# A change to a kernel

A Trainium2 kernel in Tile for eight cores. Each change is traced through the code before it is run; then its result is given, and at the end why.

## The inputs

From the reference program:

~~~python
kernel_name = 'mk_prb_d1_jaxref_r4_6cadab'
~~~

The reference program's inputs, by name, type and shape, before any split over the cores:

~~~text
L0_attn_x: bfloat16 [4, 1024, 512]
L0_attn_Wq_down: bfloat16 [512, 192]
L0_attn_q_norm_w: bfloat16 [192]
L0_attn_Wq_up: bfloat16 [192, 2048]
L0_attn_Wq_pe: bfloat16 [192, 1024]
L0_attn_Wkv_down: bfloat16 [512, 128]
L0_attn_kv_norm_w: bfloat16 [128]
L0_attn_Wkv_up: bfloat16 [128, 2048]
L0_attn_Wk_pe: bfloat16 [512, 64]
L0_attn_k_pe_norm_w: bfloat16 [64]
L0_attn_Wo: bfloat16 [2048, 512]
L0_ffn_weight: bfloat16 [512, 512]
L0_ffn_rram_variation: bfloat16 [512, 512]
~~~

## The kernel

This version passes the check below. Lines that stand in the diff are not repeated here, as marked.

~~~python
import ml_dtypes
# ... lines 2 to 112 stand in the diff
            else:
                nc.scalar.activation(o, i, AF.Copy, scale=scale)
        def dve_copy(o, i, scale=None):
            if scale is None:
                nc.vector.tensor_copy(o, i)
            else:
                nc.vector.tensor_scalar(o, i, scale, None, ALU.mult)
        cnt = [0]
# ... lines 121 to 302 stand in the diff
            else:
                P = pdg[dgc[0] % NDG]
# ... lines 305 to 319 stand in the diff
            for e in range(2):
                pv4 = po[e][:, 0:258].rearrange("p (b c) -> p b c", c=129)
                r = r_all[:, j, 4 * g + 2 * e:4 * g + 2 * e + 2]
                nc.vector.reciprocal(r, pv4[:, :, 128])
                nc.vector.tensor_tensor(on[:, 2 * e:2 * e + 2, :], pv4[:, :, 0:128], r.unsqueeze(2).to_broadcast([128, 2, 128]), ALU.mult)
            return on
        def otrans(on):
            pt = psG.tile([128, 4, 128], BF16, name="pt", tag="g")
            for hh in range(4):
                nc.tensor.transpose(pt[:, hh, :], on[:, hh, :], ident[:])
            oT = ap_.tile([128, 4, 128], BF16, name="oT", tag="oT", bufs=4)
            ev(oT[:], pt[:])
# ... lines 332 to 360 stand in the diff
        pend = []
# ... lines 362 to 384 stand in the diff
                jj, gg, onn = pend.pop(0)
                oT = otrans(onn)
                if gg == 0:
                    pms[jj] = psG.tile([128, 512], F32, name="pm", tag="g")
                oproj(jj, gg, oT, pms[jj])
                if gg == 3:
                    finish(jj, pms.pop(jj))
~~~

## The check

Each version is built for the chip and then run in the instruction-level simulator with its race detector on. The run must end, and the outputs must be finite and agree with the reference within bounds. A version can fail by a data race, a semaphore race, a deadlock, NaN or inf, wrong values, a read of memory that it has not written, or a refusal by the build. The simulator fills memory that was never written with NaN and refuses most reads of bytes that still belong to an earlier tile. Tile gives a tile its slot at its first write; tiles of one tag take their slots in the order in which the code first writes them, while other ready work may be reordered; a deadlock over slots is found when the kernel is built.

## Change 1, to the kernel above

~~~diff
--- before.py
+++ after.py
@@ -2,111 +2,131 @@
 import numpy as np
 import concourse.bass as bass
 from concourse import mybir
+from concourse.libnrt import PhysicalAddress, get_dma_mask_from_physical, logical_to_physical_core_id
 F32 = mybir.dt.float32
 BF16 = mybir.dt.bfloat16
 AF = mybir.ActivationFunctionType
 ALU = mybir.AluOpType
+POOL = mybir.EngineType.Pool
 T = 1024
 D = 512
 H = 16
 SCALE = (128 + 64) ** (-0.5)
 def input_shard_spec():
-    return {"L0_attn_x": (("core_a", "core_b"), None, None)}
+    all8 = ("core_a", "core_b", "hbm")
+    return {
+        "L0_attn_x": (("core_a", "core_b"), None, None),
+        "L0_attn_Wq_up": (None, all8),
+        "L0_attn_Wo": (all8, None),
+        "L0_ffn_weight": (all8, None),
+        "L0_ffn_rram_variation": (all8, None),
+    }
 def _tables():
     inv = (1.0 / np.float32(10000.0) ** (np.arange(0, 64, 2, dtype=np.float32) / np.float32(64))).astype(np.float32)
     pos = np.arange(T, dtype=np.float32)
     fr = np.outer(pos, inv).astype(np.float32)
     emb = np.concatenate([fr, fr], axis=-1)
     cos, sin = np.cos(emb).astype(np.float32), np.sin(emb).astype(np.float32)
-    cosn = cos.reshape(8, 128, 64).transpose(1, 0, 2)
     sgn = np.concatenate([-np.ones(32), np.ones(32)]).astype(np.float32)
-    sinn = (sin * sgn).reshape(8, 128, 64).transpose(1, 0, 2)
-    nat = np.concatenate([cosn.reshape(128, 512), sinn.reshape(128, 512)], axis=1).astype(np.float32)
+    nat = np.zeros((2, 128, 2, 4, 64), np.float32)
     csq = np.zeros((2, 128, 512), np.float32)
-    mask = np.zeros((2, 128, 64), np.float32)
+    mask = np.zeros((2, 128, 2, 64), np.float32)
     for h in range(2):
         p = np.array([256 * j + 128 * b + 64 * h + r for j in range(4) for b in range(2) for r in range(64)])
         csq[h, :64] = cos[p].T
         csq[h, 64:] = sin[p].T
-        mask[h] = (np.arange(128)[:, None] <= np.arange(64)[None, :] + 64 * h).astype(np.float32)
-    return nat.astype(ml_dtypes.bfloat16), csq, mask.astype(ml_dtypes.bfloat16), np.eye(128).astype(ml_dtypes.bfloat16)
+        nat[h, :, 0] = cos[p].reshape(4, 128, 64).transpose(1, 0, 2)
+        nat[h, :, 1] = (sin * sgn)[p].reshape(4, 128, 64).transpose(1, 0, 2)
+        tri = (np.arange(64)[:, None] <= np.arange(64)[None, :]).astype(np.float32)
+        for b in range(2):
+            mask[h, 64 * b:64 * b + 64, b] = tri
+            mask[h, 64 * (1 - b):64 * (1 - b) + 64, b] = float(h)
+    bf = ml_dtypes.bfloat16
+    return nat.reshape(2, 128, 512), csq, mask.reshape(2, 128, 128).astype(bf), np.eye(128).astype(bf)
+def route(arm, rank):
+    lg = arm.logical - arm.logical % 8 + rank
+    phys = logical_to_physical_core_id(lg, arm.node_id_4, trn_type="TRN2")
+    pa = PhysicalAddress.from_phys(phys)
+    return pa, get_dma_mask_from_physical(int(arm) % 128, phys)
+def engines(mask, first, n):
+    es = [e for e in range(16) if mask >> e & 1]
+    return sum(1 << e for e in es[first:first + n])
 def kernel(tc, ins, outs):
+    from contextlib import ExitStack
     nc = tc.nc
-    x = ins["L0_attn_x"]
     out = outs[0]
     nat_np, csq_np, mask_np, id_np = _tables()
-    nat_d = nc.inline_tensor(nat_np, name="rope_nat")
+    nat_d = nc.inline_tensor(nat_np, name="rope_keys")
     csq_d = nc.inline_tensor(csq_np, name="rope_own")
     mask_d = nc.inline_tensor(mask_np, name="cmask")
     id_d = nc.inline_tensor(id_np, name="ident")
-    half = nc.sync.partition_id() % 2
     nc.scalar.preload_act_table_set("natural_log_exp_and_others")
-    from contextlib import ExitStack
     with ExitStack() as es:
         cp = es.enter_context(tc.sbuf_pool(name="const", bufs=1))
         ep = es.enter_context(tc.sbuf_pool(name="early", bufs=1))
         ap_ = es.enter_context(tc.sbuf_pool(name="attn", bufs=1))
         psS = es.enter_context(tc.psum_pool(name="psS", bufs=2))
         psG = es.enter_context(tc.psum_pool(name="psG", bufs=4))
-        xnat = ep.tile([128, 8, 512], BF16, name="xnat")
+        recv = cp.tile([128, 4, 256], BF16, name="recv")
+        wqaG = cp.tile([128, 8, 512], BF16, name="wqaG")
+        woG = cp.tile([128, 8, 1280], BF16, name="woG")
+        every = [cp.tile([128, 8, 512], BF16, name=f"every{j}") for j in range(4)]
+        cc = es.enter_context(tc.collective(
+            replica_groups=[list(range(8))],
+            shared_outs=[recv[:], wqaG[:], woG[:]] + [e[:] for e in every], sems=7))
+        body(nc, tc, cc, ins, out, cp, ep, ap_, psS, psG, recv, wqaG, woG, every, nat_d, csq_d, mask_d, id_d)
+def body(nc, tc, cc, ins, out, cp, ep, ap_, psS, psG, recv, wqaG, woG, every, nat_d, csq_d, mask_d, id_d):
+        s_kv, s_wqa, s_wo, *s_out = cc.sems
+        x = ins["L0_attn_x"]
+        pid = nc.sync.partition_id()
+        half = pid % 2
         xown = cp.tile([128, 4, 512], BF16, name="xown")
         wd = ep.tile([128, 4, 384], BF16, name="wd")
-        wkv = ep.tile([128, 2048], BF16, name="wkv")
-        wqup = ep.tile([128, 2, 2048], BF16, name="wqup", tag="bigw", bufs=2)
+        wkv = ep.tile([128, 2, 128], BF16, name="wkv")
+        wqup = ep.tile([128, 2, 256], BF16, name="wqup")
+        wo = ep.tile([128, 2, 512], BF16, name="wo")
+        fw = ep.tile([64, 512], BF16, name="fw")
+        fr = ep.tile([64, 512], BF16, name="fr")
         wper = ep.tile([128, 2, 16, 64], BF16, name="wper")
         wpe = cp.tile([128, 2, 16, 2, 64], BF16, name="wpe")
         ident = cp.tile([128, 128], BF16, name="ident")
-        maskt = cp.tile([128, 64], BF16, name="maskt")
+        maskt = cp.tile([128, 2, 64], BF16, name="maskt")
         csq = cp.tile([128, 512], F32, name="csq")
-        nat = ep.tile([128, 2, 8, 64], BF16, name="nat")
+        nat = ep.tile([128, 2, 4, 64], F32, name="nat")
         qnw = cp.tile([128, 2], BF16, name="qnw")
         kvw = cp.tile([128, 1], BF16, name="kvw")
         kpw = cp.tile([128, 64], BF16, name="kpw")
         qnwf = cp.tile([128, 2], F32, name="qnwf")
         kvwf = cp.tile([128, 1], F32, name="kvwf")
-        xb = x[0].rearrange("(i p) d -> p i d", p=128)
-        xo = x[0].rearrange("(j b h r) d -> b h r j d", b=2, h=2, r=64)
-        nc.gpsimd.memset(wqup[64:128, 1, :], 0.0)
+        eps = cp.tile([128, 2], F32, name="eps")
+        nc.gpsimd.memset(eps[:, 0:1], 1e-5)
+        nc.gpsimd.memset(eps[:, 1:2], 1e-6)
+        nc.vector.memset(wqup[64:128, 1, :], 0.0)
         nc.gpsimd.memset(wper[64:128, 1, :, :], 0.0)
         nc.gpsimd.memset(qnw[:], 0.0)
+        xo = x[0].rearrange("(j b h r) d -> b h r j d", b=2, h=2, r=64)
         nc.scalar.dma_start(ident[:], id_d[:, :])
-        for q in range(4):
-            nc.sync.dma_start(xnat[:, 2 * q:2 * q + 2, :], xb[:, 2 * q:2 * q + 2, :])
-            if q == 0:
-                nc.scalar.dma_start(wd[:, :, 0:128], ins["L0_attn_Wkv_down"].rearrange("(k p) n -> p k n", p=128))
-                nc.scalar.dma_start(wd[:, :, 128:192], ins["L0_attn_Wk_pe"].rearrange("(k p) n -> p k n", p=128))
-        for b2 in range(2):
-            nc.sync.dma_start(xown[64 * b2:64 * b2 + 64, :, :], xo[b2, bass.ds(half, 1)].squeeze(0))
+        nc.scalar.dma_start(wqup[:, 0, :], ins["L0_attn_Wq_up"][0:128, :])
+        nc.scalar.dma_start(wqup[0:64, 1, :], ins["L0_attn_Wq_up"][128:192, :])
+        nc.sync.dma_start(wkv[:], ins["L0_attn_Wkv_up"].rearrange("c (a r d) -> r c a d", a=2, r=8)[bass.ds(pid, 1)].squeeze(0))
+        for q in range(2):
+            for b2 in range(2):
+                nc.sync.dma_start(xown[64 * b2:64 * b2 + 64, 2 * q:2 * q + 2, :], xo[b2, bass.ds(half, 1), :, 2 * q:2 * q + 2].squeeze(0))
+        nc.scalar.dma_start(wd[:, :, 0:128], ins["L0_attn_Wkv_down"].rearrange("(k p) n -> p k n", p=128))
+        nc.scalar.dma_start(wd[:, :, 128:192], ins["L0_attn_Wk_pe"].rearrange("(k p) n -> p k n", p=128))
+        nc.scalar.dma_start(wd[:, :, 192:384], ins["L0_attn_Wq_down"].rearrange("(k p) n -> p k n", p=128))
         nc.gpsimd.dma_start(kpw[:], ins["L0_attn_k_pe_norm_w"][:].unsqueeze(0).to_broadcast([128, 64]))
-        nc.sync.dma_start(wkv[:], ins["L0_attn_Wkv_up"][:, :])
-        nc.scalar.dma_start(wd[:, :, 192:384], ins["L0_attn_Wq_down"].rearrange("(k p) n -> p k n", p=128))
         nc.gpsimd.dma_start(kvw[:], ins["L0_attn_kv_norm_w"][:].unsqueeze(1))
         nc.gpsimd.dma_start(qnw[:, 0:1], ins["L0_attn_q_norm_w"][0:128].unsqueeze(1))
         nc.gpsimd.dma_start(qnw[0:64, 1:2], ins["L0_attn_q_norm_w"][128:192].unsqueeze(1))
-        nc.sync.dma_start(nat[:], nat_d[:, :].rearrange("p (a i d) -> p a i d", a=2, d=64))
-        nc.sync.dma_start(wqup[:, 0, :], ins["L0_attn_Wq_up"][0:128, :])
-        nc.sync.dma_start(wqup[0:64, 1, :], ins["L0_attn_Wq_up"][128:192, :])
+        nc.sync.dma_start(nat[:], nat_d[bass.ds(half, 1)].squeeze(0).rearrange("p (a i d) -> p a i d", a=2, d=64))
+        nc.sync.dma_start(wo[:], ins["L0_attn_Wo"].rearrange("(h p) n -> p h n", p=128))
+        nc.sync.dma_start(fw[:], ins["L0_ffn_weight"][:, :])
+        nc.sync.dma_start(fr[:], ins["L0_ffn_rram_variation"][:, :])
         nc.sync.dma_start(wper[:, 0], ins["L0_attn_Wq_pe"][0:128, :].rearrange("p (h d) -> p h d", d=64))
         nc.sync.dma_start(wper[0:64, 1], ins["L0_attn_Wq_pe"][128:192, :].rearrange("p (h d) -> p h d", d=64))
         nc.sync.dma_start(csq[:], csq_d[bass.ds(half, 1)].squeeze(0))
-        nc.sync.dma_start(maskt[:], mask_d[bass.ds(half, 1)].squeeze(0))
-        for dd in range(2):
-            nc.gpsimd.tensor_copy(wpe[:, :, :, dd, :], wper[:])
-        wo_r = ins["L0_attn_Wo"].rearrange("(h p) n -> p h n", p=128)
-        wos = []
-        for hf in range(2):
-            w = ep.tile([128, 8, 512], BF16, name="wo", tag="bigw", bufs=2)
-            nc.sync.dma_start(w[:], wo_r[:, 8 * hf:8 * hf + 8, :])
-            wos.append(w)
-        fw = ep.tile([128, 4, 512], BF16, name="fw")
-        fr = ep.tile([128, 4, 512], BF16, name="fr")
-        nc.sync.dma_start(fw[:], ins["L0_ffn_weight"].rearrange("(k p) n -> p k n", p=128))
-        nc.sync.dma_start(fr[:], ins["L0_ffn_rram_variation"].rearrange("(k p) n -> p k n", p=128))
-        nc.vector.tensor_copy(qnwf[:], qnw[:])
-        nc.vector.tensor_copy(kvwf[:], kvw[:])
-        eps = cp.tile([128, 2], F32, name="eps")
-        nc.gpsimd.memset(eps[:, 0:1], 1e-5)
-        nc.gpsimd.memset(eps[:, 1:2], 1e-6)
+        nc.sync.dma_start(maskt[:], mask_d[bass.ds(half, 1)].squeeze(0).rearrange("p (a d) -> p a d", a=2))
         def act_copy(o, i, scale=None):
             if scale is None:
                 nc.scalar.copy(o, i)
@@ -121,182 +141,177 @@
         def ev(o, i, scale=None):
             cnt[0] += 1
             (act_copy if cnt[0] % 2 else dve_copy)(o, i, scale)
-        ckvT = cp.tile([128, 1024], BF16, name="ckvT")
-        kpeT = cp.tile([128, 1024], BF16, name="kpeT")
+        wkT = ep.tile([128, 2, 128], BF16, name="wkT")
+        wqT = ep.tile([128, 4, 128], BF16, name="wqT")
+        pt = psG.tile([128, 4, 128], BF16, name="pt", tag="g")
+        for i in range(2):
+            nc.tensor.transpose(pt[:, i, :], wkv[:, i, :], ident[:])
+        act_copy(wkT[:], pt[:, 0:2, :])
+        pt = psG.tile([128, 4, 128], BF16, name="pt", tag="g")
+        for c in range(2):
+            for i in range(2):
+                nc.tensor.transpose(pt[:, 2 * c + i, :], wqup[:, c, 128 * i:128 * i + 128], ident[:])
+        dve_copy(wqT[:], pt[:])
+        pw = psG.tile([128, 512], F32, name="pw", tag="g")
+        for i in range(4):
+            nc.tensor.matmul(pw[:, 128 * i:128 * i + 128], wqT[:, i, :], wkT[:, 0, :], start=(i == 0), stop=(i == 3))
+        wqaS = ep.tile([128, 512], BF16, name="wqaS")
+        act_copy(wqaS[:], pw[:])
+        cc.remote_dma_broadcast_einops(wqaG[:], wqaS[:], remote_sem=s_wqa, repeat="R p f -> S p R f")
+        cc.wait_inc(s_wqa, 16, acquire=[wqaG[:]])
+        ckvT = cp.tile([128, 4, 2, 128], BF16, name="ckvT")
+        kpeT = cp.tile([128, 4, 2, 128], BF16, name="kpeT")
         cqT = cp.tile([128, 2, 512], BF16, name="cqT")
-        ckv1 = cp.tile([128, 8, 130], BF16, name="ckv1")
-        kn = ep.tile([128, 8, 64], F32, name="kn")
-        nc.gpsimd.memset(ckv1[:, :, 128:130], 1.0)
-        mv = ep.tile([128, 12, 2], F32, name="mv")
-        rst = ep.tile([128, 12], F32, name="rst")
-        ss = ep.tile([128, 24], F32, name="ss")
-        nc.gpsimd.memset(ss[:], 1.0)
-        rs2 = ep.tile([128, 24], F32, name="rs2")
+        ckv1 = cp.tile([128, 4, 2, 130], BF16, name="ckv1")
+        kn = ep.tile([128, 4, 64], F32, name="kn")
+        stg = ep.tile([128, 4, 256], BF16, name="stg")
+        nc.gpsimd.memset(ckv1[:, :, :, 128:130], 1.0)
+        mv = ep.tile([128, 4, 2], F32, name="mv")
+        lt = ep.tile([128, 4], F32, name="lt")
+        rst = ep.tile([128, 4], F32, name="rst")
+        ss = ep.tile([128, 4, 3], F32, name="ss")
+        lt2 = ep.tile([128, 4, 3], F32, name="lt2")
+        rs2 = ep.tile([128, 4, 3], F32, name="rs2")
         cqn = ep.tile([128, 4, 256], BF16, name="cqn")
-        nc.gpsimd.memset(cqn[:], 0.0)
-        def ln_pair(src, t0, tag):
-            for t in (0, 1):
+        nc.gpsimd.memset(cqn[:, :, 192:256], 0.0)
+        t1 = ep.tile([128, 4, 64], F32, name="t1")
+        t2 = ep.tile([128, 4, 64], F32, name="t2")
+        kr = stg[:, :, 128:256]
+        pds = []
+        for q in range(2):
+            js = slice(2 * q, 2 * q + 2)
+            for j in (2 * q, 2 * q + 1):
                 st = ep.tile([128, 6], F32, name="st", tag="st", bufs=4)
-                nc.vector.bn_stats(st[:], src[:, t, :])
-                nc.vector.bn_aggr(mv[:, t0 + t, :], st[:])
-            lt = ep.tile([128, 2], F32, name="lt", tag="lt", bufs=4)
-            nc.scalar.activation(lt[:], mv[:, t0:t0 + 2, 1], AF.Ln, bias=eps[:, 0:1])
-            nc.scalar.activation(rst[:, t0:t0 + 2], lt[:], AF.Exp, scale=-0.5)
-        def xt_tile(src, t0):
-            xn = ep.tile([128, 512], BF16, name="xn", tag="xn", bufs=3)
-            nc.vector.tensor_scalar(xn[:], src, mv[:, t0, 0:1], rst[:, t0:t0 + 1], ALU.subtract, ALU.mult)
-            pt = psG.tile([128, 4, 128], BF16, name="pt", tag="g")
-            for k in range(4):
-                nc.tensor.transpose(pt[:, k, :], xn[:, 128 * k:128 * k + 128], ident[:])
-            xT = ep.tile([128, 4, 128], BF16, name="xT", tag="xT", bufs=3)
-            ev(xT[:], pt[:])
-            return xT
-        def rstd(dst, src, n):
-            lt = ep.tile([128, 8], F32, name="lt2", tag="lt2", bufs=4)
-            w = src.shape[-1]
-            nc.scalar.activation(lt[:, 0:w], src, AF.Ln, bias=eps[:, 1:2], scale=1.0 / n)
-            nc.scalar.activation(dst, lt[:, 0:w], AF.Exp, scale=-0.5)
-        sq = ep.tile([128, 192], BF16, name="sqj", tag="sqj", bufs=2)
-        for q in range(4):
-            ln_pair(xnat[:, 2 * q:2 * q + 2, :], 2 * q, "n")
-            pss = []
-            for t in range(2):
-                i = 2 * q + t
-                xT = xt_tile(xnat[:, i, :], i)
-                pd = psS.tile([128, 1024], F32, name="ps", tag="ps")
+                nc.vector.bn_stats(st[:], xown[:, j, :])
+                nc.vector.bn_aggr(mv[:, j, :], st[:])
+            nc.scalar.activation(lt[:, js], mv[:, js, 1], AF.Ln, bias=eps[:, 0:1])
+            nc.scalar.activation(rst[:, js], lt[:, js], AF.Exp, scale=-0.5)
+            for j in (2 * q, 2 * q + 1):
+                xn = ep.tile([128, 512], BF16, name="xn", tag="xn", bufs=4)
+                nc.vector.tensor_scalar(xn[:], xown[:, j, :], mv[:, j, 0:1], rst[:, j:j + 1], ALU.subtract, ALU.mult)
+                pt = psS.tile([128, 4, 128], BF16, name="pt", tag="ps")
                 for k in range(4):
-                    nc.tensor.matmul(pd[:, 0:192], xT[:, k, :], wd[:, k, 0:192], start=(k == 0), stop=(k == 3))
-                sq = ep.tile([128, 192], BF16, name="sqj", tag="sqj", bufs=2)
-                nc.scalar.activation(sq[:, 0:128], pd[:, 0:128], AF.Square, accum_out=ss[:, i:i + 1])
-                nc.scalar.activation(sq[:, 128:192], pd[:, 128:192], AF.Square, accum_out=ss[:, 8 + i:9 + i])
-                rstd(rs2[:, i:i + 1], ss[:, i:i + 1], 128)
-                rstd(rs2[:, 8 + i:9 + i], ss[:, 8 + i:9 + i], 64)
-                nc.vector.tensor_scalar(ckv1[:, i, 0:128], pd[:, 0:128], rs2[:, i:i + 1], None, ALU.mult)
-                nc.vector.scalar_tensor_tensor(kn[:, i, :], pd[:, 128:192], rs2[:, 8 + i:9 + i], kpw[:], ALU.mult, ALU.mult)
-        for q in range(2):
-            ln_pair(xown[:, 2 * q:2 * q + 2, :], 8 + 2 * q, "o")
-            for t in range(2):
-                j = 2 * q + t
-                xT = xt_tile(xown[:, j, :], 8 + j)
-                pd = psS.tile([128, 1024], F32, name="ps", tag="ps")
+                    nc.tensor.transpose(pt[:, k, :], xn[:, 128 * k:128 * k + 128], ident[:])
+                xT = ep.tile([128, 4, 128], BF16, name="xT", tag="xT", bufs=4)
+                ev(xT[:], pt[:])
+                pd = psG.tile([128, 512], F32, name="pd", tag="g")
                 for k in range(4):
-                    nc.tensor.matmul(pd[:, 0:192], xT[:, k, :], wd[:, k, 192:384], start=(k == 0), stop=(k == 3))
-                sq = ep.tile([128, 192], BF16, name="sqj", tag="sqj", bufs=2)
-                nc.scalar.activation(sq[:], pd[:, 0:192], AF.Square, accum_out=ss[:, 16 + j:17 + j])
-                rstd(rs2[:, 16 + j:17 + j], ss[:, 16 + j:17 + j], 192)
-                nc.vector.tensor_scalar(cqn[:, j, 0:192], pd[:, 0:192], rs2[:, 16 + j:17 + j], None, ALU.mult)
+                    nc.tensor.matmul(pd[:, 0:384], xT[:, k, :], wd[:, k, :], start=(k == 0), stop=(k == 3))
+                for s, (a, b) in enumerate(((0, 128), (128, 192), (192, 384))):
+                    sq = ep.tile([128, 192], BF16, name="sqj", tag="sqj", bufs=2)
+                    nc.scalar.activation(sq[:, 0:b - a], pd[:, a:b], AF.Square, scale=float((b - a) ** -0.5), accum_out=ss[:, j, s:s + 1])
+                pds.append(pd)
+            nc.scalar.activation(lt2[:, js], ss[:, js], AF.Ln, bias=eps[:, 1:2])
+            nc.scalar.activation(rs2[:, js], lt2[:, js], AF.Exp, scale=-0.5)
+            for j in (2 * q, 2 * q + 1):
+                pd = pds[j]
+                nc.vector.tensor_scalar(stg[:, j, 0:128], pd[:, 0:128], rs2[:, j, 0:1], None, ALU.mult)
+                nc.vector.scalar_tensor_tensor(kn[:, j, :], pd[:, 128:192], rs2[:, j, 1:2], kpw[:], ALU.mult, ALU.mult)
+                nc.vector.tensor_scalar(cqn[:, j, 0:192], pd[:, 192:384], rs2[:, j, 2:3], None, ALU.mult)
+        nc.vector.tensor_tensor(t1[:], kn[:], nat[:, 0], ALU.mult)
+        nc.gpsimd.tensor_tensor(t2[:, :, 0:32], kn[:, :, 32:64], nat[:, 1, :, 0:32], ALU.mult)
+        nc.gpsimd.tensor_tensor(t2[:, :, 32:64], kn[:, :, 0:32], nat[:, 1, :, 32:64], ALU.mult)
+        nc.vector.tensor_tensor(kr[:, :, 0:64], t1[:], t2[:], ALU.add)
+        nc.vector.tensor_copy(kr[:, :, 64:96], kr[:, :, 32:64])
+        nc.vector.tensor_scalar(kr[:, :, 96:128], kr[:, :, 0:32], -1.0, None, ALU.mult)
+        for arm in tc.SwitchCoreId([POOL], n=256):
+            pa, msk = route(arm, arm.logical % 8 ^ 1)
+            cc.remote_dma_fused([
+                bass.RemoteDMATransfer(
+                    dma_engine_mask=engines(msk, 8 * b2, 8),
+                    srcs=[stg[64 * b2:64 * b2 + 64]],
+                    dsts=[bass.Dst(recv[64 * (1 - b2):64 * (1 - b2) + 64], rid=pa.rid, pnc=pa.pnc, write_sem=s_kv.sem)],
+                    alu_op=bass.HOSTGEN_ALU_COPY)
+                for b2 in range(2)])
+        cc.wait_inc(s_kv, 16, acquire=[recv[:]])
         for c in range(2):
-            pt = psG.tile([128, 4, 128], BF16, name="pt", tag="g")
+            pt = psS.tile([128, 4, 128], BF16, name="pt", tag="ps")
             for j in range(4):
                 nc.tensor.transpose(pt[:, j, :], cqn[:, j, 128 * c:128 * c + 128], ident[:])
             ev(cqT[:, c, :], pt[:].rearrange("p a b -> p (a b)"), qnwf[:, c:c + 1])
-        kr = ep.tile([128, 8, 2, 64], BF16, name="kr")
-        t1 = ep.tile([128, 8, 64], F32, name="fa", tag="fa", bufs=2)
-        t2 = ep.tile([128, 8, 64], F32, name="fb", tag="fb", bufs=2)
-        nc.gpsimd.tensor_tensor(t1[:], kn[:], nat[:, 0], ALU.mult)
-        nc.gpsimd.tensor_tensor(t2[:, :, 0:32], kn[:, :, 32:64], nat[:, 1, :, 0:32], ALU.mult)
-        nc.gpsimd.tensor_tensor(t2[:, :, 32:64], kn[:, :, 0:32], nat[:, 1, :, 32:64], ALU.mult)
-        nc.vector.tensor_tensor(kr[:, :, 0, :], t1[:], t2[:], ALU.add)
-        nc.vector.tensor_copy(kr[:, :, 1, 0:32], kr[:, :, 0, 32:64])
-        nc.vector.tensor_scalar(kr[:, :, 1, 32:64], kr[:, :, 0, 0:32], -1.0, None, ALU.mult)
-        for a in range(2):
-            pt = psG.tile([128, 4, 128], BF16, name="pt", tag="g")
-            for i in range(4):
-                nc.tensor.transpose(pt[:, i, :], ckv1[:, 4 * a + i, 0:128], ident[:])
-            ev(ckvT[:, 512 * a:512 * a + 512], pt[:].rearrange("p a b -> p (a b)"), kvwf[:, 0:1])
-        for a in range(2):
-            pt = psG.tile([128, 4, 128], BF16, name="pt", tag="g")
-            for i in range(4):
-                nc.tensor.transpose(pt[:, i, :], kr[:, 4 * a + i].rearrange("p a b -> p (a b)"), ident[:])
-            ev(kpeT[:, 512 * a:512 * a + 512], pt[:].rearrange("p a b -> p (a b)"))
-        wkT = ep.tile([128, 16, 128], BF16, name="wkT")
-        for a in range(4):
-            pt = psG.tile([128, 4, 128], BF16, name="pt", tag="g")
-            for i in range(4):
-                nc.tensor.transpose(pt[:, i, :], wkv[:, (4 * a + i) * 128:(4 * a + i + 1) * 128], ident[:])
-            ev(wkT[:, 4 * a:4 * a + 4, :], pt[:])
-        wqa = cp.tile([128, 2, 16, 128], BF16, name="wqa")
-        def wqa_group(g):
-            wqT = ep.tile([128, 2, 4, 128], BF16, name="wqT", tag="wqT", bufs=2)
-            for c in range(2):
-                pt = psG.tile([128, 4, 128], BF16, name="pt", tag="g")
-                for i in range(4):
-                    h = 4 * g + i
-                    nc.tensor.transpose(pt[:, i, :], wqup[:, c, h * 128:(h + 1) * 128], ident[:])
-                ev(wqT[:, c], pt[:])
-            pw = psS.tile([128, 1024], F32, name="ps", tag="ps")
-            for c in range(2):
-                for i in range(4):
-                    h = 4 * g + i
-                    nc.tensor.matmul(pw[:, c * 512 + i * 128:c * 512 + i * 128 + 128], wqT[:, c, i, :], wkT[:, h // 2, :],
-                                     start=(i == 0), stop=(i == 3))
-            ev(wqa[:, :, 4 * g:4 * g + 4, :], pw[:].rearrange("p (c a b) -> p c a b", c=2, b=128))
-        wvo = cp.tile([128, 16, 512], BF16, name="wvo")
-        def wvo_group(g):
-            for i in range(0, 4, 2):
-                h = 4 * g + i
-                pw = psS.tile([128, 1024], F32, name="ps", tag="ps")
-                for e in range(2):
-                    nc.tensor.matmul(pw[:, 512 * e:512 * e + 512], wkT[:, 8 + h // 2, :], wos[h // 8][:, h % 8 + e, :], start=True, stop=True)
-                ev(wvo[:, h:h + 2, :].rearrange("p a b -> p (a b)"), pw[:], kvwf[:, 0:1])
+        nc.vector.tensor_copy(qnwf[:], qnw[:])
+        nc.vector.tensor_copy(kvwf[:], kvw[:])
+        for dd in range(2):
+            nc.vector.tensor_copy(wpe[:, :, :, dd, :], wper[:])
+        def key_side(src, b0):
+            for b2 in range(2):
+                p = 64 * (b2 ^ b0)
+                nc.vector.tensor_copy(ckv1[p:p + 64, :, b2, 0:128], src[p:p + 64, :, 0:128])
+            for dst, lo, sc in ((ckvT, 0, kvwf[:, 0:1]), (kpeT, 128, None)):
+                pt = psS.tile([128, 4, 2, 64], BF16, name="pt", tag="ps")
+                for j in range(4):
+                    nc.tensor.transpose(pt[:, j].rearrange("p a b -> p (a b)"), src[:, j, lo:lo + 128], ident[:])
+                for b2 in range(2):
+                    p = 64 * (b2 ^ b0)
+                    ev(dst[:, :, b2, p:p + 64], pt[:, :, b2 ^ b0, :], sc)
+        key_side(stg, 0)
+        woS = ep.tile([128, 1280], BF16, name="woS")
+        wr = ep.tile([128, 512], BF16, name="wr")
+        nc.gpsimd.memset(wr[64:128, :], 0.0)
+        pw = psS.tile([128, 1024], F32, name="ps", tag="ps")
+        for e in range(2):
+            nc.tensor.matmul(pw[:, 512 * e:512 * e + 512], wkT[:, 1, :], wo[:, e, :], start=True, stop=True)
+        ev(woS[:, 0:1024], pw[:], kvwf[:, 0:1])
+        fa = ep.tile([64, 512], F32, name="fa")
+        fb = ep.tile([64, 512], F32, name="fb")
+        nc.vector.tensor_scalar(fa[:], fw[:], 0.2, 0.6, ALU.is_gt, ALU.mult)
+        nc.vector.tensor_scalar(fb[:], fw[:], -0.2, -0.6, ALU.is_lt, ALU.mult)
+        nc.gpsimd.tensor_tensor(fa[:], fa[:], fb[:], ALU.add)
+        nc.gpsimd.tensor_tensor(wr[0:64, :], fa[:], fr[:], ALU.add)
+        pt = psG.tile([128, 4, 128], BF16, name="pt", tag="g")
+        for c in range(4):
+            nc.tensor.transpose(pt[:, c, :], wr[:, 128 * c:128 * c + 128], ident[:])
+        ev(woS[:, 1024:1280].rearrange("p (a b) -> p a b", b=64), pt[:, :, 0:64])
+        cc.remote_dma_broadcast_einops(woG[:], woS[:], remote_sem=s_wo, repeat="R p f -> S p R f")
+        cc.wait_inc(s_wo, 16, acquire=[woG[:]])
+        key_side(recv, 1)
         qa = cp.tile([128, 16, 512], BF16, name="qa")
         qp = cp.tile([128, 16, 512], BF16, name="qp")
         def qproj(h):
             pq = psS.tile([128, 1024], F32, name="ps", tag="ps")
             for c in range(2):
-                nc.tensor.matmul(pq[:, 0:512], wqa[:, c, h, :], cqT[:, c, :], start=(c == 0), stop=(c == 1))
+                nc.tensor.matmul(pq[:, 0:512], wqaG[:, h // 2, 256 * c + 128 * (h % 2):256 * c + 128 * (h % 2) + 128], cqT[:, c, :], start=(c == 0), stop=(c == 1))
             for c in range(2):
                 nc.tensor.matmul(pq[:, 512:1024], wpe[:, c, h].rearrange("p a b -> p (a b)"), cqT[:, c, :],
                                  start=(c == 0), stop=(c == 1))
             nc.scalar.copy(qa[:, h, :], pq[:, 0:512])
             nc.vector.tensor_tensor(qp[:, h, :], pq[:, 512:1024], csq[:], ALU.mult)
         xqT = cp.tile([128, 4, 512], BF16, name="xqT")
-        fwT = cp.tile([128, 4, 512], BF16, name="fwT")
-        wr = fr
-        xq = ep.tile([128, 4, 512], BF16, name="xq", tag="xnat")
-        def ffn_pool():
-            for j in range(4):
-                t = ep.tile([128, 512], F32, name="fa", tag="fa", bufs=2)
-                b = ep.tile([128, 512], F32, name="fb", tag="fb", bufs=2)
-                nc.gpsimd.tensor_scalar(t[:], xown[:, j, :], mv[:, 8 + j, 0:1], rst[:, 8 + j:9 + j], ALU.subtract, ALU.mult)
-                nc.gpsimd.tensor_scalar(b[:], t[:], -0.33, -0.5, ALU.is_lt, ALU.mult)
-                nc.gpsimd.tensor_scalar(t[:], t[:], 0.33, 0.5, ALU.is_gt, ALU.mult)
-                nc.gpsimd.tensor_tensor(xq[:, j, :], t[:], b[:], ALU.add)
-            for k in range(4):
-                a = ep.tile([128, 512], F32, name="fa", tag="fa", bufs=2)
-                b = ep.tile([128, 512], F32, name="fb", tag="fb", bufs=2)
-                nc.gpsimd.tensor_scalar(a[:], fw[:, k, :], 0.2, 0.6, ALU.is_gt, ALU.mult)
-                nc.gpsimd.tensor_scalar(b[:], fw[:, k, :], -0.2, -0.6, ALU.is_lt, ALU.mult)
-                nc.gpsimd.tensor_tensor(a[:], a[:], b[:], ALU.add)
-                nc.gpsimd.tensor_tensor(wr[:, k, :], a[:], fr[:, k, :], ALU.add)
-        def ffn_tr(k, isw):
+        thr = ep.tile([128, 2, 4], F32, name="thr")
+        std = ep.tile([128, 4], F32, name="std")
+        def ffn_x():
+            nc.scalar.activation(std[:], lt[:], AF.Exp, scale=0.5)
+            nc.vector.scalar_tensor_tensor(thr[:, 0], std[:], 0.33, mv[:, :, 0], ALU.mult, ALU.add)
+            nc.vector.scalar_tensor_tensor(thr[:, 1], std[:], -0.33, mv[:, :, 0], ALU.mult, ALU.add)
+        def ffn_tr(j):
+            lo = ep.tile([128, 512], BF16, name="xlo", tag="xlo", bufs=2)
+            xq = ep.tile([128, 512], BF16, name="xq", tag="xq", bufs=2)
+            nc.vector.tensor_scalar(lo[:], xown[:, j, :], thr[:, 1, j:j + 1], None, ALU.is_lt)
+            nc.vector.scalar_tensor_tensor(xq[:], xown[:, j, :], thr[:, 0, j:j + 1], lo[:], ALU.is_gt, ALU.subtract)
             pt = psG.tile([128, 4, 128], BF16, name="pt", tag="g")
-            src, dst = (wr, fwT) if isw else (xq, xqT)
             for c in range(4):
-                nc.tensor.transpose(pt[:, c, :], src[:, k, 128 * c:128 * c + 128], ident[:])
-            ev(dst[:, :, 128 * k:128 * k + 128], pt[:])
+                nc.tensor.transpose(pt[:, c, :], xq[:, 128 * c:128 * c + 128], ident[:])
+            ev(xqT[:, :, 128 * j:128 * j + 128], pt[:], 0.5)
         NDG = 3
         pdg = [cp.tile([128, 2, 4, 128], BF16, name=f"pdg{i}") for i in range(NDG)]
         for t in pdg:
             nc.gpsimd.memset(t[:, 1, :, 0:64], 0.0)
         dgc = [0]
         r_all = cp.tile([128, 4, 16], F32, name="r_all")
-        every = {}
         def scores(j, g, c):
             ps = psS.tile([128, 1024], F32, name="ps", tag="ps")
             qs = qa[:, 4 * g:4 * g + 4, 128 * j:128 * j + 128]
             qs2 = qp[:, 4 * g:4 * g + 4, 128 * j:128 * j + 128]
             last = c == j
             for s in range(2):
-                kt = 2 * c + s
                 if last and s == 1:
                     o = ps[:, 512:768]
                     a, b = qs[:, :, 64:128], qs2[:, :, 64:128]
                 else:
                     o = ps[:, 512 * s:512 * s + 512]
                     a, b = qs, qs2
-                nc.tensor.matmul(o, ckvT[:, 128 * kt:128 * kt + 128], a, start=True, stop=False)
-                nc.tensor.matmul(o, kpeT[:, 128 * kt:128 * kt + 128], b, start=False, stop=True)
+                nc.tensor.matmul(o, ckvT[:, c, s, :], a, start=True, stop=False)
+                nc.tensor.matmul(o, kpeT[:, c, s, :], b, start=False, stop=True)
             if not last:
                 P = ap_.tile([128, 2, 4, 128], BF16, name="P", tag="P", bufs=4)
                 nc.scalar.activation(P[:].rearrange("p a b c -> p (a b c)"), ps[:], AF.Exp, scale=SCALE)
@@ -305,15 +320,15 @@
                 dgc[0] += 1
                 nc.scalar.activation(P[:, 0].rearrange("p b c -> p (b c)"), ps[:, 0:512], AF.Exp, scale=SCALE)
                 nc.scalar.activation(P[:, 1, :, 64:128], ps[:, 512:768].rearrange("p (b c) -> p b c", c=64), AF.Exp, scale=SCALE)
-                m = maskt[:].unsqueeze(1).to_broadcast([128, 4, 64])
-                nc.vector.tensor_tensor(P[:, 0, :, 0:64], P[:, 0, :, 0:64], m, ALU.mult)
-                nc.vector.tensor_tensor(P[:, 1, :, 64:128], P[:, 1, :, 64:128], m, ALU.mult)
+                for s in range(2):
+                    m = maskt[:, s].unsqueeze(1).to_broadcast([128, 4, 64])
+                    nc.vector.tensor_tensor(P[:, s, :, 64 * s:64 * s + 64], P[:, s, :, 64 * s:64 * s + 64], m, ALU.mult)
             return P
         def pv(j, g, c, P, po):
             for s in range(2):
                 kt = 2 * c + s
                 for hh in range(4):
-                    nc.tensor.matmul(po[hh // 2][:, (hh % 2) * 129:(hh % 2) * 129 + 129], P[:, s, hh, :], ckv1[:, kt, 0:129],
+                    nc.tensor.matmul(po[hh // 2][:, (hh % 2) * 129:(hh % 2) * 129 + 129], P[:, s, hh, :], ckv1[:, c, s, 0:129],
                                      start=(kt == 0 and hh % 2 == 0), stop=(kt == 2 * j + 1 and hh % 2 == 1))
         def norm(j, g, po):
             on = ap_.tile([128, 4, 128], BF16, name="on", tag="on", bufs=3)
@@ -332,29 +347,33 @@
             return oT
         def oproj(j, g, oT, pm):
             for hh in range(4):
-                nc.tensor.matmul(pm[:], oT[:, hh, :], wvo[:, 4 * g + hh, :], start=(g == 0 and hh == 0), stop=False)
+                nc.tensor.matmul(pm[:], oT[:, hh, :], woG[:, (4 * g + hh) // 2, 512 * (hh % 2):512 * (hh % 2) + 512], start=(g == 0 and hh == 0), stop=False)
         def finish(j, pm):
             for k in range(4):
-                nc.tensor.matmul(pm[:], xqT[:, k, 128 * j:128 * j + 128], fwT[:, k, :], start=False, stop=(k == 3))
+                nc.tensor.matmul(pm[:], xqT[:, k, 128 * j:128 * j + 128], woG[:, :, 1024 + 64 * k:1088 + 64 * k], start=False, stop=(k == 3))
             res = ap_.tile([128, 512], BF16, name="res", tag="res", bufs=2)
             nc.vector.tensor_tensor(res[:], pm[:], xown[:, j, :], ALU.add)
-            ev_t = ap_.tile([128, 8, 512], BF16, name="every", tag="every", bufs=2)
-            with tc.collective(replica_groups=[list(range(8))], shared_outs=[ev_t[:]], sems=1) as cc:
-                (recv,) = cc.sems
-                cc.remote_dma_broadcast_einops(ev_t[:], res[:], remote_sem=recv, repeat="R p f -> S p R f")
-                cc.wait_inc(recv, 16, acquire=[ev_t[:]])
+            ev_t = every[j]
+            for arm in tc.SwitchCoreId([POOL], n=256):
+                rank = arm.logical % 8
+                pa, msk = route(arm, 0)
+                cc.remote_dma(ev_t[:, rank, :], res[:], remote_sem=s_out[j], pid=pa.pnc, routing_id=pa.rid,
+                              dma_engine_mask=engines(msk, 0, 8))
+                if rank == 0:
+                    cc.wait_inc(s_out[j], 64, acquire=[ev_t[:]])
             orr = out.rearrange("b (j b2 h r) d -> j b2 h r b d", b2=2, h=2, r=64)
             e4 = ev_t[:].rearrange("p (b h) d -> p b h d", h=2)
             for b2 in range(2):
                 for h in range(2):
                     eng = nc.sync if h else nc.gpsimd
                     eng.dma_start(orr[j, b2, h], e4[64 * b2:64 * b2 + 64, :, h, :])
-        ffn_pool()
-        wqa_group(0)
-        for h in range(4):
-            qproj(h)
+        ffn_x()
+        for e in every:
+            nc.gpsimd.memset(e[:], 0.0)
         units = [(j, g) for j in (3, 2, 1, 0) for g in range(4)]
         chunks = [(j, g, c) for (j, g) in units for c in range(j + 1)]
+        for h in range(8):
+            qproj(h)
         Ps = {}
         pos = {}
         pms = {}
@@ -362,23 +381,15 @@
         Ps[chunks[0]] = scores(*chunks[0])
         for n, ch in enumerate(chunks):
             j, g, c = ch
-            if j == 3 and g < 3:
-                if c == 0:
-                    wqa_group(g + 1)
-                else:
-                    for h in ((0, 1), (2,), (3,))[c - 1]:
-                        qproj(4 * (g + 1) + h)
+            if j == 3 and g < 2:
+                qproj(8 + 4 * g + c)
             if n + 1 < len(chunks):
                 Ps[chunks[n + 1]] = scores(*chunks[n + 1])
             if c == 0:
                 pos[(j, g)] = [psG.tile([128, 512], F32, name="po", tag="g") for _ in range(2)]
             pv(j, g, c, Ps.pop(ch), pos[(j, g)])
-            if j == 3 and c == 2:
-                wvo_group(g)
-            if j == 3 and g == 3:
-                ffn_tr(c, True)
             if j == 3 and g == 2:
-                ffn_tr(c, False)
+                ffn_tr(c)
             if c == j:
                 pend.append((j, g, norm(j, g, pos.pop((j, g)))))
             while pend and ((c >= 1 or j == 0) and pend[0][:2] != (j, g) or n == len(chunks) - 1):
~~~

### Trace

1. The hunks, in order.
   - Header: shard specs for `L0_attn_Wq_up`, `L0_attn_Wo` and the two ffn tensors; tables regrouped by half; `route` and `engines` added.
   - Body setup: one collective with seven semaphores and seven shared outputs (`recv`, `wqaG`, `woG`, four `every`); weight tiles shrunk to a share; loads moved; the copies into `qnwf`, `kvwf` and `wpe` leave the setup block.
   - Early phase: `wqaS` computed and broadcast; own 512 rows only, through `pd` in `psG` tag `g`; `stg` exchanged with the partner core; `key_side`; `woS` broadcast.
   - Query and ffn: `qproj` indexes `wqaG`; the `thr` arithmetic of `ffn_x` and the compares of `ffn_tr` on VectorE.
   - Scores and PV: indices `[:, c, s, ...]`, and a mask per `s`.
   - Finish and main loop: sends to rank 0 with wait value 64, zero memsets of `every`, eight `qproj` calls before the loop.

2. Do the tables match their tiles? `nat` has shape (2, 128, 2, 4, 64), reshaped to (2, 128, 512), and F32 goes to an F32 tile. `mask` becomes (2, 128, 128) bf16 for `maskt` [128, 2, 64]. For half 0, key tile b has `tri` on partitions 64b to 64b+63 and 0 on the other 64; for half 1 the other 64 hold 1, the partner's earlier rows. Causal order is kept.

3. Is the share of each weight the right head? `wkv` takes `r=pid` of "c (a r d)", so kv head pid, for K and V. `wqup` holds 256 columns, heads 2·pid and 2·pid+1. In `pw`, column block i = 2c + head. `qproj` reads `wqaG[:, h // 2, 256 * c + 128 * (h % 2) ...]`: for h=0, c=0 columns 0 to 127; for h=7, c=1 source rank 3, columns 384 to 511; for h=15, c=1 rank 7, columns 384 to 511. They agree. Only i=0 of `pw` has `start`; the later blocks use other columns of the bank, whose cleared bits make them overwrite, the idiom the Trainium skill allows for disjoint columns.

4. Do PSUM slots run out? `psS` has two slots of 4 KiB, four banks; `psG` has four one-bank slots. Tag `g` is first written by `pt`, `pt`, `pw`, then `pd` for j=0 to 3. Each `pd` ends with its three VectorE reads in its own `q` pass, and the transposes of `xn` use `psS`. For q=1 slots come back from `pt`, `pw` and earlier `pd` tiles, whose readers wait on no tile of q=1. No cycle appears.

5. Are the statistics written before they are read? Each `ss[:, j, s:s + 1]` is the `accum_out` of one Square, for s=0, 1, 2, before the Ln on `ss[:, js]`. The scale (b−a)^−0.5 turns the sum of squares into a mean, so the bias 1e-6 alone remains. `eps` is set by two memsets at the top. `cqn[:, :, 192:256]` is zeroed and 0:192 is written per j. This group is sound.

6. Does the new order keep every operand written? Take `qnwf`. The setup hunk removes

   `-        nc.vector.tensor_copy(qnwf[:], qnw[:])`

   and the early hunk adds the same call back. Its place matters. After `cc.wait_inc(s_kv, 16, acquire=[recv[:]])` the code traces

   `for c in range(2):` with four transposes of `cqn`, then `ev(cqT[:, c, :], pt[:].rearrange("p a b -> p (a b)"), qnwf[:, c:c + 1])`,

   and only after that loop `nc.vector.tensor_copy(qnwf[:], qnw[:])`. Before the loop the lines naming `qnwf` reduce to its `cp.tile([128, 2], F32, name="qnwf")`. The memset and the DMAs fill `qnw`, another tile of dtype BF16.

7. Does `ev` really read the scale? Four `ev` calls on `xT` leave `cnt[0]` at 4. For c=0 the count becomes 5, odd, so `act_copy` runs `nc.scalar.activation(o, i, AF.Copy, scale=scale)` with `qnwf[:, 0:1]`. For c=1 the count is 6, so `dve_copy` runs `nc.vector.tensor_scalar(o, i, scale, None, ALU.mult)` with `qnwf[:, 1:2]`. Both read per-partition scalars from the tile.

8. Could Tile reorder the copy ahead of the reads? Dependencies come from the traced access history. In trace order the two reads precede the copy, so the copy is a write after a read and must follow them. It cannot move up. The tile also gets its slot at its first write, so at the reads it has neither slot nor content. If addresses were nonetheless given, the bytes hold NaN. The first event is a read of memory never written, on every schedule and on all eight cores.

9. Is `kvwf` in the same case? Its copy stands beside that of `qnwf`, and its first readers are `key_side(stg, 0)` and the `woS` evacuation, both later. `wpe` is also copied before `qproj`. Only `qnwf` is out of order.

10. Does the exchange land correctly? Two transfers of eight engines each reach `s_kv` 16. Partner rows of `b2` go to `recv[64 * (1 - b2) ...]`, and `key_side(recv, 1)` reads p = 64·(b2^1), the same rows. In `finish`, eight senders on eight engines each would give 64, matching the wait in rank 0's arm, if each engine posts one.

11. Are the memsets of `every` ordered against remote sends? Core 1 may send `every[3]` after its own memset, but the printed lines give no explicit wait on core 0's memset. Whether the Pool order before the `woG` broadcast or a ready signal covers it is not printed. Only rank 0 gathers real rows; the other cores store zeros, and which core's output is compared is not printed either. Both are possible faults, met later than step 8.

12. Weighing: the `qnwf` read is certain and comes early, before any `every` traffic or output. The possible race on `every` and the zero outputs rank below it. NaN on the way would only be the consequence of the same unwritten read. The forecast is a failure by a read of never-written memory.

Verdict before the run: it reads memory that it has not written, or goes out of bounds (chance of passing: 3 in 100).

### Result

The version read memory that it had not written, or went out of bounds.

~~~text
concourse.bass_interp.WorkerFailure: Worker process crashed during simulation: 1 (exit code 1), 2 (exit code 1), 3 (exit code 1), 4 (exit code 1), 5 (exit code 1), 6 (exit code 1), 7 (exit code 1), 8 (exit code 1)
Worker 1 raised RuntimeError: Attempt to read data for sbuf tensor qnwf_138 (id: 29) accessed memory that's uninitialized
(The other workers' errors are in this exception's `raised`, and on stderr.)
~~~

## Trying a fix

Steps 6 to 8 found this fault. The message's `qnwf_138` is the tile `qnwf`, read as scale by the `cqT` evacuations before its only write, `nc.vector.tensor_copy(qnwf[:], qnw[:])`. That copy has to be traced before the loop; 138 and id 29 only label the tensor.

~~~diff
--- before.py
+++ after.py
@@ -225,4 +225,5 @@
                 for b2 in range(2)])
         cc.wait_inc(s_kv, 16, acquire=[recv[:]])
+        nc.vector.tensor_copy(qnwf[:], qnw[:])
         for c in range(2):
             pt = psS.tile([128, 4, 128], BF16, name="pt", tag="ps")
@@ -230,5 +231,4 @@
                 nc.tensor.transpose(pt[:, j, :], cqn[:, j, 128 * c:128 * c + 128], ident[:])
             ev(cqT[:, c, :], pt[:].rearrange("p a b -> p (a b)"), qnwf[:, c:c + 1])
-        nc.vector.tensor_copy(qnwf[:], qnw[:])
         nc.vector.tensor_copy(kvwf[:], kvw[:])
         for dd in range(2):
~~~

Both `ev` reads of `qnwf` now follow its copy in trace order, and `qnw` is filled by the memset and DMAs well before. No tile or count is added. `kvwf` and `wpe` already precede their readers. The remaining risk lies behind the first fault: the memsets of `every` against remote sends, the 64 increments of `s_out`, and the zeros stored by cores other than rank 0. None of these is shown to be wrong by the printed lines. Chance of passing: 77 in 100.

The patched version failed with a data race.

~~~text
concourse.bass_interp.WorkerRaceCondition: Worker process crashed during simulation: 1 (exit code 1)
Worker 1 raised bass_rust.RaceCondition: Multi-core race on every3_116: prior op issued by core 0, current op issued by core 0 (detected on core 0)
WRITE(every3_116) without proper synchronization with prior op WRITE(every3_116) which is core 0 Pool instruction #27, but this WRITE is only synchronized with core 0 Pool instructions through #25.
Prior Instruction I-670 :  PL Memset out=[dt.bfloat16@every3_116_set:[[4096, 128], [1, 4096]]] mode=Const constant=0  update:S[Pool_88]++1 layer=timed_kernel
[cut]
~~~

### A second try, on top of the first

The first fault is gone; the race that step 11 left open, which it hid, now shows. Prior write I-670 zeroes all of `every3`, 8 times 512 = 4096 elements on 128 partitions, as core 0's Pool instruction #27. The current write, also issued by core 0, is ordered only after #25. The message is cut before its name; likely it is rank 0's own `cc.remote_dma` in `finish(3, ...)`. The change opens one collective over every `every` tile first and traces `nc.gpsimd.memset(e[:], 0.0)` long afterwards, so nothing printed orders a send, from core 0 or a peer, after the zeroing. A local wait at the send would leave the seven peers uncovered. The zeroing of all four tiles has to precede the collective's opening, whose readiness likely covers earlier writes of `shared_outs`. The zeros stay, since other ranks store them.

~~~diff
--- before.py
+++ after.py
@@ -72,4 +72,6 @@
         woG = cp.tile([128, 8, 1280], BF16, name="woG")
         every = [cp.tile([128, 8, 512], BF16, name=f"every{j}") for j in range(4)]
+        for e in every:
+            nc.vector.memset(e[:], 0.0)
         cc = es.enter_context(tc.collective(
             replica_groups=[list(range(8))],
@@ -369,6 +371,4 @@
                     eng.dma_start(orr[j, b2, h], e4[64 * b2:64 * b2 + 64, :, h, :])
         ffn_x()
-        for e in every:
-            nc.gpsimd.memset(e[:], 0.0)
         units = [(j, g) for j in (3, 2, 1, 0) for g in range(4)]
         chunks = [(j, g, c) for (j, g) in units for c in range(j + 1)]
~~~

All four memsets are traced before the collective opens, and on VectorE, so a Pool instruction that depends on them needs a wait across engines. Tile sizes and counts stay as they were. The risk is that opening the collective does not wait for earlier writes of `shared_outs`, or that its readiness does not order a core's send to itself. The zero outputs of the other ranks also remain untested. Chance of passing: 70 in 100.

The patched version passed the check.

The run confirms that the copy into `qnwf` before the loop and zeroing before the collective opens pass together; the patched version was not run on a chip. The patch cures both faults. That readiness covers the zeroing rests on the try's "likely". No other printed place needs mending.

## Why change 1 failed

The check refuses a per-partition scale read from memory never written, and Tile takes its dependencies from the order of the code, so a copy traced after its readers becomes a write after a read and stays behind them. Before the change the copy stood in the setup block, ahead of the loop.

The second fault has its own rule. A send that writes a shared output needs order after every earlier write of those bytes, on the core that receives them; standing later in the code on the same engine is not enough for the detector. Before the change each `finish` opened its own collective over a fresh `ev_t`, and no memset of it came after the opening.

The result on a chip would be harmed by the first fault too: the scale applied to `cqT` would be whatever bytes lie there, and every `qproj` reads `cqT`. Not run on a chip.

The trace in hindsight. The forecast was right. Step 6 decided it; step 7's parity and step 9's clearing of `kvwf` and `wpe` recount correctly. Step 8's "If addresses were nonetheless given" was a hedge: the run reached that read, so the tile did have an address, against "neither slot" in that step. Step 11's doubt about the memsets of `every` was a real second fault, which the first one hid. Step 11 looked at a send from core 1 and an unprinted ready signal; the race reported was between two writes of core 0 itself, so the run says nothing of the peers' sends. Step 11 also left open whether the Pool order before the `woG` broadcast covers the memsets. The printed code answers that: the memsets stand after that broadcast, so nothing traced up to it waits for them. Step 12 ranked that doubt below the `qnwf` read, and the runs met the two in that order. Step 10's "if each engine posts one" was a guess. The patched version keeps the sends, the wait for 64 and the gather on rank 0 alone, so neither that count nor the zeros on the other cores fails the check.

To carry over. When a block of small setup copies is moved down past other code, find the first read of each destination, scalar operands passed through a helper included, and check that the copy still precedes it in the code. When a buffer becomes a shared output of one long collective, check that its local initialization is ordered, on the receiving core, before every send into it; here, placing it before the collective opens was enough for the check.
